# A change to a kernel

A Trainium2 kernel in Tile. Each change is traced through the code before it is run; then its result is given, and at the end why.

## The inputs

From the reference program:

~~~python
kernel_name = 'mk_seq_preln_d1_jaxref_r4_85541d'
_drawn_inputs = setup_inputs
def setup_inputs(seed: int=0):
    np.random.seed(seed)
    _w = jnp.asarray
    def _L0_attn_setup():
        import jax, jax.numpy as jnp
        import numpy as np
        B, T, D, H = (64, 128, 256, 256)
        key = jax.random.key(seed)
        k1, k2, k3 = jax.random.split(key, 3)
        scale = 0.02
        return {'x': jax.random.normal(k1, (B, T, D), dtype=jnp.float32), 'Wi': jax.random.normal(k2, (H, D), dtype=jnp.float32) * scale, 'bi': jnp.zeros((H,), dtype=jnp.float32), 'Wh': jax.random.normal(k3, (H, H), dtype=jnp.float32) * scale, 'bh': jnp.zeros((H,), dtype=jnp.float32)}
    _L0_attn_in = _L0_attn_setup()
    def _L0_ffn_setup():
        import jax, jax.numpy as jnp
        import numpy as np
        B, T, D = (4, 512, 256)
        H, DH, E, SEL = (8, 64, 5, 2)
        def _topk_mask(logits, k):
            _, idx = jax.lax.top_k(logits, k)
            return jnp.sum(jax.nn.one_hot(idx, logits.shape[-1], dtype=logits.dtype), axis=-2)
        key = jax.random.key(seed)
        ks = jax.random.split(key, 7)
        s = 0.02
        x = jax.random.normal(ks[0], (B, T, D), dtype=jnp.float32)
        Wq = jax.random.normal(ks[1], (D, H * DH), dtype=jnp.float32) * s
        Wk = jax.random.normal(ks[2], (D, H * DH), dtype=jnp.float32) * s
        Ws = jax.random.normal(ks[3], (D, H * E), dtype=jnp.float32) * s
        Wd = jax.random.normal(ks[4], (D, H * E), dtype=jnp.float32) * s
        Wv = jax.random.normal(ks[5], (E, D, DH), dtype=jnp.float32) * s
        Wo = jax.random.normal(ks[6], (E, DH, D), dtype=jnp.float32) * s
        return {'x': x, 'Wq': Wq, 'Wk': Wk, 'Ws': Ws, 'Wd': Wd, 'Wv': Wv, 'Wo': Wo}
    _L0_ffn_in = _L0_ffn_setup()
    _d = {'L0_attn_x': _L0_attn_in['x'], 'L0_attn_Wi': _L0_attn_in['Wi'], 'L0_attn_bi': _L0_attn_in['bi'], 'L0_attn_Wh': _L0_attn_in['Wh'], 'L0_attn_bh': _L0_attn_in['bh'], 'L0_ffn_Wq': _L0_ffn_in['Wq'], 'L0_ffn_Wk': _L0_ffn_in['Wk'], 'L0_ffn_Ws': _L0_ffn_in['Ws'], 'L0_ffn_Wd': _L0_ffn_in['Wd'], 'L0_ffn_Wv': _L0_ffn_in['Wv'], 'L0_ffn_Wo': _L0_ffn_in['Wo']}
    _x0 = _d['L0_attn_x']
    _d['L0_attn_x'] = jax.random.normal(jax.random.fold_in(jax.random.key(seed), 1), (2, 2048, 256), dtype=_x0.dtype)
    del _x0
    return _d
def setup_inputs(seed=0):
    import zlib
    import numpy as np
    out = dict(_drawn_inputs(seed))
    spreads = {'L0_attn_bi': (0.0, 0.1), 'L0_attn_bh': (0.0, 0.1)}
    factors = {'L0_ffn_Wq': 8.0,
     'L0_ffn_Wk': 8.0,
     'L0_ffn_Ws': 7.448,
     'L0_ffn_Wd': 5.795,
     'L0_ffn_Wv': 2.752,
     'L0_ffn_Wo': 2.773}
    for name, (base, spread) in spreads.items():
        noise = np.random.default_rng([zlib.crc32(name.encode()), seed]).standard_normal(out[name].shape)
        drawn = base * np.exp(spread * noise) if base else spread * noise
        out[name] = jnp.asarray(drawn.astype(out[name].dtype))
    for name, factor in factors.items():
        out[name] = (out[name] * factor).astype(out[name].dtype)
    return out
~~~

## The kernel

This version passes the check below.

~~~python
from contextlib import ExitStack
import concourse.bass as bass
import concourse.tile as tile
from concourse import mybir
from concourse.masks import make_identity
from concourse._compat import with_exitstack
F32 = mybir.dt.float32
I32 = mybir.dt.int32
AF = mybir.ActivationFunctionType
ALU = mybir.AluOpType
AX = mybir.AxisListType
P = 128
EPS = 1e-5
PSUM = bass.MemoryType.PSUM
@with_exitstack
def rnn_then_switchhead_kernel(
    ctx: ExitStack,
    tc: tile.TileContext,
    x: bass.AP,
    WiT: bass.AP,
    bi: bass.AP,
    WhT: bass.AP,
    bh: bass.AP,
    Wq: bass.AP,
    Wk: bass.AP,
    Ws: bass.AP,
    Wd: bass.AP,
    Wv: bass.AP,
    Wo: bass.AP,
    out: bass.AP,
):
    nc = tc.nc
    B, T, D = x.shape
    E, _, DH = Wv.shape
    H = Wq.shape[1] // DH
    KC = D // P
    NCH = T // P
    NP = H // 2
    QB = 512
    NQ = T // QB
    QS = QB // P
    ED = E * DH
    HE = H * E
    SCALE = float(DH) ** -0.5
    const = ctx.enter_context(tc.tile_pool(name="const", bufs=1))
    keep = ctx.enter_context(tc.tile_pool(name="keep", bufs=1))
    rw = ctx.enter_context(ExitStack())
    rconst = rw.enter_context(tc.tile_pool(name="rconst", bufs=1))
    xt = []
    for c in range(NCH):
        t = rconst.tile([P, B, D], F32, tag=f"x{c}", name=f"x{c}")
        xt.append(t)
    dram = ctx.enter_context(tc.tile_pool(name="dram", bufs=1, space=bass.MemoryType.DRAM))
    x1d = dram.tile([NCH, P, B, D], F32, name="x1d")
    xvd = dram.tile([B, NCH // 4, P, 4, DH, E], F32, name="xvd")
    def load_x(c):
        nc.sync.dma_start(
            out=xt[c], in_=x.rearrange("b (n s) d -> s n b d", s=NCH)[c]
        )
    load_x(0)
    wi = rconst.tile([P, KC, D], F32, name="wi")
    wh = rconst.tile([P, KC, D], F32, name="wh")
    bias = rconst.tile([P, 2, KC], F32, name="bias")
    bsum = rconst.tile([P, KC], F32, name="bsum")
    nc.scalar.dma_start(out=wi, in_=WiT.rearrange("(c p) h -> p c h", p=P))
    nc.scalar.dma_start(out=wh, in_=WhT.rearrange("(c p) h -> p c h", p=P))
    with nc.allow_non_contiguous_dma(reason="two columns of biases"):
        nc.scalar.dma_start(out=bias[:, 0, :], in_=bi.rearrange("(c p) -> p c", p=P))
        nc.scalar.dma_start(out=bias[:, 1, :], in_=bh.rearrange("(c p) -> p c", p=P))
    nc.vector.tensor_tensor(bsum, bias[:, 0, :], bias[:, 1, :], ALU.add)
    ident = const.tile([P, P], F32, name="ident")
    make_identity(nc, ident)
    for c in range(1, NCH):
        load_x(c)
    wsd = const.tile([P, KC, 2 * HE], F32, name="wsd")
    nc.scalar.dma_start(out=wsd[:, :, 0:HE], in_=Ws.rearrange("(c p) g -> p c g", p=P))
    nc.scalar.dma_start(out=wsd[:, :, HE:], in_=Wd.rearrange("(c p) g -> p c g", p=P))
    wq = const.tile([P, KC, H * DH], F32, name="wq")
    wk = const.tile([P, KC, H * DH], F32, name="wk")
    wv = const.tile([P, KC, E, DH], F32, name="wv")
    wo = const.tile([P, (ED + P - 1) // P, D], F32, name="wo")
    nc.sync.dma_start(out=wq, in_=Wq.rearrange("(c p) h -> p c h", p=P))
    nc.sync.dma_start(out=wk, in_=Wk.rearrange("(c p) h -> p c h", p=P))
    for kc in range(KC):
        nc.sync.dma_start(
            out=wv[:, kc], in_=Wv[:, kc * P : (kc + 1) * P, :].rearrange("e p k -> p e k")
        )
    wo_rows = Wo.rearrange("e k d -> (e k) d")
    o_chunks = [(i, min(P, ED - i)) for i in range(0, ED, P)]
    for i, (r0, n) in enumerate(o_chunks):
        nc.sync.dma_start(out=wo[0:n, i, :], in_=wo_rows[r0 : r0 + n, :])
    fold = const.tile([P, DH], F32, name="fold")
    nc.vector.tensor_tensor(fold, ident[:, 0:DH], ident[:, DH:P], ALU.add)
    ones32 = const.tile([P, 32], F32, name="ones32")
    nc.vector.memset(ones32, 1.0)
    lower = const.tile([P, E, E], F32, name="lower")
    nc.vector.memset(lower, 0.0)
    for e in range(1, E):
        nc.vector.memset(lower[:, e, 0:e], 1.0)
    xn2T = keep.tile([P, KC, B, T], F32, name="xn2T")
    gates_all = keep.tile([P, NCH, B, 2 * HE], F32, name="gates_all")
    gates = [gates_all[:, c] for c in range(NCH)]
    def layer_norm(pool, dst, src, nm):
        st = pool.tile([P, B, 6], F32, tag="ln_st", name=f"st{nm}")
        mv = pool.tile([P, B, 2], F32, tag="ln_mv", name=f"mv{nm}")
        for b in range(B):
            nc.vector.bn_stats(st[:, b, :], src[:, b, :])
            nc.vector.bn_aggr(mv[:, b, :], st[:, b, :])
        v = pool.tile([P, B], F32, tag="ln_v", name=f"v{nm}")
        nc.vector.tensor_scalar(v, mv[:, :, 1], EPS, None, ALU.add)
        half = pool.tile([P, B], I32, tag="ln_i", name=f"i{nm}")
        nc.vector.tensor_scalar(half, v.bitcast(I32), 1, None, ALU.logical_shift_right)
        y = pool.tile([P, B], I32, tag="ln_y", name=f"y{nm}")
        nc.vector.tensor_scalar(y, half, -1.0, float(0x5F3759DF), ALU.mult, ALU.add)
        y = y.bitcast(F32)
        for n in range(4):
            a = pool.tile([P, B], F32, tag="ln_a", name=f"a{nm}_{n}")
            nc.vector.scalar_tensor_tensor(a, y, -0.5, y, ALU.mult, ALU.mult)
            h = pool.tile([P, B], F32, tag="ln_h", name=f"h{nm}_{n}")
            nc.vector.tensor_tensor(h, a, v, ALU.mult)
            z = pool.tile([P, B], F32, tag="ln_z", name=f"z{nm}_{n}")
            nc.vector.scalar_tensor_tensor(z, h, 1.5, y, ALU.add, ALU.mult)
            y = z
        for b in range(B):
            nc.vector.tensor_scalar(
                dst[:, b, :],
                src[:, b, :],
                mv[:, b, 0:1],
                y[:, b : b + 1],
                ALU.subtract,
                ALU.mult,
            )
    S = NCH
    NS = P
    rst = rw.enter_context(tc.tile_pool(name="rst", bufs=1))
    xi = rst.tile([P, KC, S, B, NS], F32, name="xi")
    hs = rst.tile([P, KC, S, B, NS], F32, name="hs")
    ends = rst.tile([P, KC, B, NS + 1], F32, name="ends")
    ones = rst.tile([P, 1], F32, name="ones")
    nc.vector.memset(ends, 0.0)
    nc.vector.memset(ones, 1.0)
    with tc.tile_pool(name="prep", bufs=2) as pp, tc.tile_pool(
        name="lna", bufs=3
    ) as lnp, tc.tile_pool(name="ps_xi", bufs=4, space=PSUM) as ps_xi, tc.tile_pool(
        name="ps_t", bufs=2, space=PSUM
    ) as ps_t:
        for c in range(NCH):
            xn = pp.tile([P, B, D], F32, tag="xn", name=f"xn{c}")
            layer_norm(lnp, xn, xt[c], f"a{c}")
            tp = ps_t.tile([P, KC, B, P], F32, tag="tp", name=f"tpa{c}")
            for kc in range(KC):
                for b in range(B):
                    nc.tensor.transpose(
                        tp[:, kc, b, :], xn[:, b, kc * P : (kc + 1) * P], ident
                    )
            xnT = pp.tile([P, KC, B, P], F32, tag="xnT", name=f"xnT{c}")
            nc.vector.tensor_copy(xnT, tp)
            for mc in range(KC):
                px = ps_xi.tile([P, B, P], F32, tag="px", name=f"px{c}_{mc}")
                for kc in range(KC):
                    nc.tensor.matmul(
                        px.rearrange("p b n -> p (b n)"),
                        lhsT=wi[:, kc, mc * P : (mc + 1) * P],
                        rhs=xnT[:, kc].rearrange("p b n -> p (b n)"),
                        start=kc == 0,
                        stop=kc == KC - 1,
                    )
                nc.scalar.activation(
                    xi[:, mc, c], px, AF.Identity, bias=bsum[:, mc : mc + 1]
                )
    TOL = 4 * 2.0**-23
    with tc.tile_pool(name="step", bufs=3) as sp, tc.tile_pool(
        name="ps_h", bufs=1, space=PSUM
    ) as ps_h, tc.tile_pool(name="ps_c", bufs=1, space=PSUM) as ps_c:
        def run(nm, from_zero, keep_states):
            prev = None if from_zero else (lambda kc, b: ends[:, kc, b, 0:NS])
            for s in range(S):
                dst = {}
                if keep_states:
                    h = hs[:, :, s]
                elif s == S - 1:
                    h = ends[:, :, :, 1:]
                else:
                    h = sp.tile([P, KC, B, NS], F32, tag="h", name=f"h{nm}_{s}")
                for b in range(B):
                    if prev is None:
                        for mc in range(KC):
                            nc.scalar.activation(h[:, mc, b, :], xi[:, mc, s, b, :], AF.Tanh)
                        continue
                    ph = [
                        ps_h.tile([P, NS], F32, tag=f"ph{b}_{mc}", name=f"ph{nm}_{s}_{b}_{mc}")
                        for mc in range(KC)
                    ]
                    pre = sp.tile([P, KC, NS], F32, tag=f"pre{b}", name=f"pre{nm}_{s}_{b}")
                    for mc in range(KC):
                        for kc in range(KC):
                            nc.tensor.matmul(
                                ph[mc],
                                lhsT=wh[:, kc, mc * P : (mc + 1) * P],
                                rhs=prev(kc, b),
                                start=kc == 0,
                                stop=kc == KC - 1,
                            )
                        nc.vector.tensor_tensor(
                            pre[:, mc, :], ph[mc], xi[:, mc, s, b, :], ALU.add
                        )
                        nc.scalar.activation(h[:, mc, b, :], pre[:, mc, :], AF.Tanh)
                prev = lambda kc, b, h=h: h[:, kc, b, :]
        run("a", True, False)
        run("b", False, True)
        N = KC * B * NS
        off = sp.tile([P, KC, B, NS], F32, tag="off", bufs=1, name="off")
        nc.vector.tensor_tensor(off, hs[:, :, S - 1], ends[:, :, :, 1:], ALU.subtract)
        good = sp.tile([P, KC, B, NS], F32, tag="good", bufs=1, name="good")
        nc.vector.tensor_scalar(good, off, TOL, None, ALU.is_le)
        nc.vector.scalar_tensor_tensor(good, off, -TOL, good, ALU.is_ge, ALU.mult)
        count = sp.tile([P, 1], F32, tag="count", bufs=1, name="count")
        nc.vector.tensor_reduce(count, good.rearrange("p c b n -> p (c b n)"), AX.X, ALU.add)
        pc = ps_c.tile([1, 1], F32, tag="pc", name="pc")
        nc.tensor.matmul(pc, lhsT=count, rhs=ones, start=True, stop=True)
        again = sp.tile([1, 1], I32, tag="again", bufs=1, name="again")
        nc.vector.tensor_scalar(again, pc, float(P * N) - 0.5, None, ALU.is_lt)
        flag = nc.values_load(again[0:1, 0:1], min_val=0, max_val=1)
        with tc.If(flag > 0):
            with tc.For_i(0, NS - 2, 1):
                nc.vector.tensor_copy(ends[:, :, :, 1:], hs[:, :, S - 1])
                run("c", False, True)
    with tc.tile_pool(name="rnn", bufs=2) as rp, tc.tile_pool(
        name="ln", bufs=3
    ) as lnp, tc.tile_pool(name="ps_tb", bufs=2, space=PSUM) as ps_t, tc.tile_pool(
        name="ps_g", bufs=2, space=PSUM
    ) as ps_g:
        def after(c):
            x1 = xt[c]
            xn = rp.tile([P, B, D], F32, tag="xn2", name=f"xn2_{c}")
            gl = rp.tile([P, B, 2 * HE], F32, tag="gl", name=f"gl{c}")
            def residual():
                tp = ps_t.tile([P, B, KC, P], F32, tag="tp", name=f"tpb{c}")
                for b in range(B):
                    for kc in range(KC):
                        nc.tensor.transpose(
                            tp[:, b, kc, :],
                            hs[:, kc, c, b, :],
                            ident,
                        )
                nc.vector.tensor_tensor(
                    x1, x1, tp.rearrange("p b c d -> p b (c d)"), ALU.add
                )
                nc.sync.dma_start(out=x1d[c], in_=x1)
            def norm():
                layer_norm(lnp, xn, x1, f"b{c}")
            def turn():
                tp = ps_t.tile([P, KC, B, P], F32, tag="tp", name=f"tpc{c}")
                for kc in range(KC):
                    for b in range(B):
                        nc.tensor.transpose(
                            tp[:, kc, b, :], xn[:, b, kc * P : (kc + 1) * P], ident
                        )
                nc.vector.tensor_copy(xn2T[:, :, :, c * P : (c + 1) * P], tp)
            def logits():
                pg = ps_g.tile([P, B, 2 * HE], F32, tag="pg", name=f"pg{c}")
                for b in range(B):
                    for kc in range(KC):
                        nc.tensor.matmul(
                            pg[:, b, :],
                            lhsT=xn2T[:, kc, b, c * P : (c + 1) * P],
                            rhs=wsd[:, kc, :],
                            start=kc == 0,
                            stop=kc == KC - 1,
                        )
                nc.vector.tensor_copy(gl, pg)
            def choose():
                G = B * 2 * H
                g = gl.rearrange("p b (h e) -> p (b h) e", e=E)
                other = g.unsqueeze(2).to_broadcast([P, G, E, E])
                own = g.unsqueeze(3).to_broadcast([P, G, E, E])
                gt = rp.tile([P, G, E, E], F32, tag="gt", bufs=1, name=f"gt{c}")
                eq = rp.tile([P, G, E, E], F32, tag="eq", bufs=1, name=f"eq{c}")
                nc.vector.tensor_tensor(gt, other, own, ALU.is_gt)
                nc.vector.tensor_tensor(eq, other, own, ALU.is_equal)
                eqf = eq.rearrange("p g e f -> p g (e f)")
                nc.vector.tensor_tensor(
                    eqf,
                    eqf,
                    lower.rearrange("p e f -> p (e f)").unsqueeze(1).to_broadcast([P, G, E * E]),
                    ALU.mult,
                )
                nc.vector.tensor_tensor(gt, gt, eq, ALU.add)
                rank = rp.tile([P, G, E], F32, tag="rank", name=f"rank{c}")
                nc.vector.tensor_reduce(rank, gt, AX.X, ALU.add)
                nc.vector.tensor_scalar(
                    gates[c].rearrange("p b (h e) -> p (b h) e", e=E),
                    rank,
                    1.5,
                    None,
                    ALU.is_lt,
                )
                sg = rp.tile([P, B, HE], F32, tag="sg", name=f"sg{c}")
                nc.scalar.activation(sg, gl[:, :, 0:HE], AF.Sigmoid)
                nc.vector.tensor_tensor(
                    gates[c][:, :, 0:HE], gates[c][:, :, 0:HE], sg, ALU.mult
                )
            return [residual, norm, turn, logits, choose]
        for c in range(NCH):
            for f in after(c):
                f()
    rw.close()
    U_T = NCH // 4
    LAG = U_T + 2
    RING = 2 * (LAG + 1) + 2
    big = ctx.enter_context(tc.tile_pool(name="big", bufs=1))
    ap = ctx.enter_context(tc.tile_pool(name="attn", bufs=2))
    ps_s = ctx.enter_context(tc.tile_pool(name="ps_s", bufs=2, space=PSUM))
    ps_o = ctx.enter_context(tc.tile_pool(name="ps_o", bufs=1, space=PSUM))
    ps_m = ctx.enter_context(tc.tile_pool(name="ps_m", bufs=2, space=PSUM))
    def misc(shape, nm):
        return ps_m.tile(shape, F32, tag="m", name=nm)
    heads = [(b, h) for b in range(B) for h in range(H)]
    units = [(i, n) for i in range(len(heads)) for n in range(NQ)]
    NT = len(units) * U_T
    k_of, v_of, q_of, xq_of, y_of = {}, {}, {}, {}, {}
    ring, m_of, mm_of, mx_of, top_of, o_of, den_of = {}, {}, {}, {}, {}, {}, {}
    HC = NCH // 2
    def keys(i, part):
        b, h = heads[i]
        if part == 0:
            k_of[i] = ap.tile([P, HC, P], F32, tag="k", name=f"k{i}")
        pk = misc([P, HC // 2, P], f"pk{i}_{part}")
        c0 = part * HC
        xc = xn2T[:, :, b, :].rearrange("p k (c o n) -> p k c o n", o=2, n=P)
        for kc in range(KC):
            for o in range(2):
                nc.tensor.matmul(
                    pk[o * DH : (o + 1) * DH],
                    lhsT=wk[:, kc, h * DH : (h + 1) * DH],
                    rhs=xc[:, kc, c0 // 2 : (c0 + HC) // 2, o, :],
                    start=kc == 0,
                    stop=kc == KC - 1,
                )
        nc.scalar.copy(k_of[i][:, c0 // 2 : (c0 + HC) // 2, :], pk)
    def queries(i, part):
        b, h = heads[i]
        pq = misc([P, QB], f"pq{i}_{part}")
        for kc in range(KC):
            for o in range(2):
                n = 2 * part + o
                nc.tensor.matmul(
                    pq[o * DH : (o + 1) * DH, :],
                    lhsT=wq[:, kc, h * DH : (h + 1) * DH],
                    rhs=xn2T[:, kc, b, n * QB : (n + 1) * QB],
                    start=kc == 0,
                    stop=kc == KC - 1,
                )
        q = ap.tile([P, QB], F32, tag="q", name=f"q{i}_{part}")
        qs = ap.tile([P, QB], F32, tag="qs", name=f"qs{i}_{part}")
        nc.scalar.mul(q, pq, SCALE)
        nc.sync.dma_start(out=qs[0:DH, :], in_=q[DH:P, :])
        nc.sync.dma_start(out=qs[DH:P, :], in_=q[0:DH, :])
        q_of[i, 2 * part] = (q, qs)
        q_of[i, 2 * part + 1] = (qs, q)
    def experts(b, c):
        if c % 4 == 0:
            xq_of["x", b] = ap.tile([P, 4, DH, E], F32, tag="xw", bufs=1, name=f"xw{b}_{c}")
        pv = misc([P, E, DH], f"pv{b}_{c}")
        for kc in range(KC):
            nc.tensor.matmul(
                pv.rearrange("p e k -> p (e k)"),
                lhsT=xn2T[:, kc, b, c * P : (c + 1) * P],
                rhs=wv[:, kc].rearrange("p e k -> p (e k)"),
                start=kc == 0,
                stop=kc == KC - 1,
            )
        nc.scalar.copy(xq_of["x", b][:, c % 4], pv.rearrange("p e k -> p k e"))
        if c % 4 == 3:
            nc.sync.dma_start(out=xvd[b, c // 4], in_=xq_of["x", b])
    def fetch(i, part):
        xq = ap.tile([P, 4, DH, E], F32, tag="xq", bufs=1, name=f"xq{i}_{part}")
        nc.sync.dma_start(out=xq, in_=xvd[heads[i][0], part])
        xq_of[i, part] = xq
    def mix(i, part):
        b, h = heads[i]
        if part == 0:
            v_of[i] = ap.tile([P, NCH, DH], F32, tag="v", name=f"v{i}")
        w = gates_all[:, 4 * part : 4 * part + 4, b, h * E : (h + 1) * E]
        pr = ap.tile([P, 4, DH, E], F32, tag="pr", bufs=1, name=f"pr{i}_{part}")
        nc.vector.tensor_tensor(
            pr, xq_of.pop((i, part)), w.unsqueeze(2).to_broadcast([P, 4, DH, E]), ALU.mult
        )
        xq_of["p", i, part] = pr
    def mix_sum(i, part):
        pr = xq_of.pop(("p", i, part))
        nc.vector.tensor_reduce(v_of[i][:, 4 * part : 4 * part + 4, :], pr, AX.X, ALU.add)
    def scores(t):
        i, n = units[t // HC]
        c = t % HC
        ss = ps_s.tile([P, 2, QB], F32, tag="s", name=f"s{t}")
        for o in range(2):
            half = slice(o * DH, (o + 1) * DH)
            nc.tensor.matmul(
                ss[:, o, :],
                lhsT=k_of[i][half, c, :],
                rhs=q_of[i, n][o][half, :],
                start=True,
                stop=True,
            )
        return ss
    def stage(t, ss):
        p = ap.tile([P, 2, QB], F32, tag="p", bufs=RING, name=f"p{t}")
        nc.scalar.copy(p, ss)
        ring[t] = p
    def largest(t, ss):
        u, c = t // HC, t % HC
        if c == 0:
            return
        if c == 1:
            m_of[u] = ap.tile([P, 2, QB], F32, tag="mx", bufs=1, name=f"m{u}")
        nc.vector.tensor_tensor(m_of[u], ss, ring[t - 1] if c == 1 else m_of[u], ALU.max)
        if c == HC - 1:
            mm_of[u] = ap.tile([P, QB], F32, tag="mm", bufs=1, name=f"mm{u}")
            m = m_of.pop(u)
            nc.vector.tensor_tensor(mm_of[u], m[:, 0, :], m[:, 1, :], ALU.max)
    def turn_max(u):
        pm = misc([P, QS, P], f"pm{u}")
        mm = mm_of.pop(u)
        for s in range(QS):
            nc.tensor.transpose(pm[:, s, :], mm[:, s * P : (s + 1) * P], ident)
        mx_of[u] = (pm, ap.tile([P, QS], F32, tag="mq", name=f"mq{u}"))
    def reduce_max(u):
        pm, mq = mx_of[u]
        nc.vector.tensor_reduce(mq, pm, AX.X, ALU.max)
    def spread_max(u):
        _, mq = mx_of.pop(u)
        pt = misc([P, QS, P], f"pt{u}")
        for s in range(QS):
            nc.tensor.transpose(pt[:, s, :], mq[:, s : s + 1].to_broadcast([P, P]), ident)
        top_of[u] = ap.tile([P, QB], F32, tag="top", name=f"top{u}")
        nc.scalar.copy(top_of[u], pt.rearrange("p s q -> p (s q)"))
    def subtract(t):
        u, c = t // HC, t % HC
        p = ring[t]
        nc.gpsimd.tensor_tensor(
            p, p, top_of[u].unsqueeze(1).to_broadcast([P, 2, QB]), ALU.subtract
        )
    def exponential(t):
        nc.scalar.activation(ring[t], ring[t], AF.Exp)
    def products(t):
        u, c = t // HC, t % HC
        i, _ = units[u]
        if c == 0:
            o_of[u] = ps_o.tile([P, QB], F32, tag="o", name=f"o{u}")
        for o in range(2):
            nc.tensor.matmul(
                o_of[u][o * DH : (o + 1) * DH, :],
                lhsT=v_of[i][:, 2 * c + o, :],
                rhs=ring[t][:, o, :],
                start=c == 0,
                stop=c == HC - 1,
            )
    def sums(t):
        u, c = t // HC, t % HC
        if c == 0:
            den_of[u] = ps_o.tile([P, QB], F32, tag="d", name=f"d{u}")
        for g in range(4):
            nc.tensor.matmul(
                den_of[u][32 * g : 32 * (g + 1), :],
                lhsT=ones32,
                rhs=ring[t + g // 2][:, g % 2, :],
                start=c == 0,
                stop=c == HC - 2,
                tile_position=(0, 32 * g),
            )
        ring.pop(t)
        ring.pop(t + 1)
    def take(u):
        os = ap.tile([P, QB], F32, tag="os", bufs=1, name=f"os{u}")
        nc.scalar.copy(os, o_of.pop(u))
        o_of["s", u] = os
    def take_sums(u):
        ds = ap.tile([P, QB], F32, tag="ds", bufs=1, name=f"ds{u}")
        nc.scalar.copy(ds, den_of.pop(u))
        den_of["s", u] = ds
    def close(u):
        i, n = units[u]
        b, h = heads[i]
        os, ds = o_of.pop(("s", u)), den_of.pop(("s", u))
        pd = misc([P, QS, P], f"pd{u}")
        for s in range(QS):
            nc.tensor.transpose(pd[:, s, :], ds[:, s * P : (s + 1) * P], ident)
        po = misc([P, QS, DH], f"po{u}")
        for s in range(QS):
            nc.tensor.matmul(
                po[:, s, :], lhsT=os[:, s * P : (s + 1) * P], rhs=fold, start=True, stop=True
            )
        den = ap.tile([P, QS], F32, tag="den", name=f"den{u}")
        nc.vector.tensor_reduce(
            den, pd.rearrange("p s (g r) -> p s g r", r=32)[:, :, :, 0], AX.X, ALU.add
        )
        rec = ap.tile([P, QS], F32, tag="rec", name=f"rec{u}")
        nc.vector.reciprocal(rec, den)
        mask = gates_all[:, n * QS : (n + 1) * QS, b, HE + h * E : HE + (h + 1) * E]
        mr = ap.tile([P, QS, E], F32, tag="mr", name=f"mr{u}")
        nc.vector.tensor_tensor(
            mr, mask, rec.unsqueeze(2).to_broadcast([P, QS, E]), ALU.mult
        )
        if h == 0:
            y_of[b, n] = ap.tile([P, QS, E, DH], F32, tag="y", bufs=NQ, name=f"y{b}_{n}")
        y = y_of[b, n]
        pr = y if h == 0 else ap.tile([P, QS, E, DH], F32, tag="pro", bufs=1, name=f"pro{u}")
        nc.vector.tensor_tensor(
            pr,
            po.unsqueeze(2).to_broadcast([P, QS, E, DH]),
            mr.unsqueeze(3).to_broadcast([P, QS, E, DH]),
            ALU.mult,
        )
        o_of["p", u] = (y, pr)
    def gather(u):
        y, pr = o_of.pop(("p", u))
        if y is not pr:
            nc.vector.tensor_tensor(y, y, pr, ALU.add)
    yT_of = {}
    def turn_out(b, c):
        yf = y_of[b, c // QS][:, c % QS].rearrange("p e k -> p (e k)")
        py = misc([P, len(o_chunks), P], f"py{b}_{c}")
        for k, (r0, m) in enumerate(o_chunks):
            nc.tensor.transpose(py[0:m, k, :], yf[:, r0 : r0 + m], ident)
        yT = ap.tile([P, len(o_chunks), P], F32, tag="yT", bufs=1, name=f"yT{b}_{c}")
        full = sum(m == P for _, m in o_chunks)
        nc.scalar.copy(yT[:, 0:full, :], py[:, 0:full, :])
        for k, (r0, m) in enumerate(o_chunks):
            if m < P:
                nc.scalar.copy(yT[0:m, k, :], py[0:m, k, :])
        z = ap.tile([P, D], F32, tag="z", name=f"z{b}_{c}")
        nc.sync.dma_start(out=z, in_=x1d[c, :, b, :])
        yT_of[b, c] = (yT, z)
    def project_out(b, c):
        yT, z = yT_of.pop((b, c))
        pz = misc([P, D], f"pz{b}_{c}")
        for k, (r0, m) in enumerate(o_chunks):
            nc.tensor.matmul(
                pz,
                lhsT=yT[0:m, k, :],
                rhs=wo[0:m, k, :],
                start=k == 0,
                stop=k == len(o_chunks) - 1,
            )
        nc.vector.tensor_tensor(z, pz, z, ALU.add)
        nc.sync.dma_start(out=out[b].rearrange("(n s) d -> s n d", s=NCH)[c], in_=z)
    before, behind = {}, {}
    def at(table, T, f, *a):
        table.setdefault(T, []).append(lambda: f(*a))
    H_T = NQ * U_T
    for i, (b, h) in enumerate(heads):
        T0 = i * H_T
        if i > 0:
            at(before, T0 - 2 * U_T + 1, keys, i, 0)
            at(before, T0 - 2 * U_T + 3, queries, i, 0)
            at(before, T0 - U_T + 1, keys, i, 1)
        at(before, T0 + 1, queries, i, 1)
        for part in range(4):
            T = T0 + U_T * (part - 3) if i > 0 else T0 + part
            at(behind if i > 0 else before, T - 1 if i > 0 else T, fetch, i, part)
            at(behind, T, mix, i, part)
            at(before, T + 1, mix_sum, i, part)
        if h == H - 3 and b + 1 < B:
            for c in range(NCH):
                at(behind, T0 + c, experts, b + 1, c)
    for u, (i, n) in enumerate(units):
        b, h = heads[i]
        T1 = (u + 1) * U_T
        at(before, T1, turn_max, u)
        at(before, T1, reduce_max, u)
        at(behind, T1, spread_max, u)
        at(behind, T1 + LAG, close, u)
        at(before, T1 + LAG + 1, gather, u)
        if h == H - 1:
            for s in range(QS):
                at(behind, T1 + LAG + 1 + s, turn_out, b, n * QS + s)
                at(before, T1 + LAG + 2 + s, project_out, b, n * QS + s)
    with tc.manual_schedule():
        keys(0, 0)
        queries(0, 0)
        keys(0, 1)
        for c in range(NCH):
            experts(0, c)
        for T in range(NT + LAG + U_T + 4):
            new = [t for t in (2 * T, 2 * T + 1) if T < NT]
            sub = [t for t in (2 * (T - LAG + 1), 2 * (T - LAG + 1) + 1) if 0 <= t < 2 * NT]
            old = [t for t in (2 * (T - LAG), 2 * (T - LAG) + 1) if 0 <= t < 2 * NT]
            u_old = (T - LAG) // U_T - 1
            done = (T - LAG) % U_T == 0 and 0 <= u_old < len(units)
            if done:
                take(u_old)
            if old:
                exponential(old[1])
            for t in new:
                ss = scores(t)
                stage(t, ss)
                largest(t, ss)
            if done:
                take_sums(u_old)
            for t in sub:
                subtract(t)
            for f in before.pop(T, []):
                f()
            for t in old:
                products(t)
            if old:
                sums(old[0])
            if sub:
                exponential(sub[0])
            for f in behind.pop(T, []):
                f()
        assert not before and not behind
def kernel(
    L0_attn_x,
    L0_attn_Wi,
    L0_attn_bi,
    L0_attn_Wh,
    L0_attn_bh,
    L0_ffn_Wq,
    L0_ffn_Wk,
    L0_ffn_Ws,
    L0_ffn_Wd,
    L0_ffn_Wv,
    L0_ffn_Wo,
):
    import numpy as np
    import concourse.bacc as bacc
    from concourse.bass_utils import run_bass_kernel_spmd
    ins = {
        "x": L0_attn_x,
        "WiT": np.asarray(L0_attn_Wi).T,
        "bi": L0_attn_bi,
        "WhT": np.asarray(L0_attn_Wh).T,
        "bh": L0_attn_bh,
        "Wq": L0_ffn_Wq,
        "Wk": L0_ffn_Wk,
        "Ws": L0_ffn_Ws,
        "Wd": L0_ffn_Wd,
        "Wv": L0_ffn_Wv,
        "Wo": L0_ffn_Wo,
    }
    nc = bacc.Bacc("TRN2", target_bir_lowering=False, num_devices=1)
    arrays, args = {}, []
    for name, a in ins.items():
        a = np.ascontiguousarray(a)
        arrays[f"in_{name}"] = a
        args.append(
            nc.dram_tensor(f"in_{name}", a.shape, mybir.dt.from_np(a.dtype), kind="ExternalInput").ap()
        )
    o = nc.dram_tensor("out_0", tuple(L0_attn_x.shape), F32, kind="ExternalOutput").ap()
    with tile.TileContext(nc) as tc:
        rnn_then_switchhead_kernel(tc, *args, o)
    r = run_bass_kernel_spmd(nc, [arrays], core_ids=[0])
    return r.results[0]["out_0"]
~~~

## The check

Each version is built for the chip and then run in the instruction-level simulator with its race detector on. The run must end, and the outputs must be finite and agree with the reference within bounds. A version can fail by a data race, a semaphore race, a deadlock, NaN or inf, wrong values, a read of memory that it has not written, or a refusal by the build. The simulator fills memory that was never written with NaN and refuses most reads of bytes that still belong to an earlier tile. Tile gives a tile its slot at its first write; tiles of one tag take their slots in the order in which the code first writes them, while other ready work may be reordered; a deadlock over slots is found when the kernel is built. The race detector takes semaphore waits and drains, with what follows from them, as order. Queue order serves between TensorE's matmuls and transposes, except in the row-tile case below; on another engine it does not order a compute instruction's write after an earlier compute instruction's read, whatever the distance. It also counts as data races, when nothing orders them, two engines on one PSUM bank and 32-partition quadrant, reads included; two matmuls from different row tiles of one tiling mode into one bank and quadrant; and two Pool instructions in which different Q7 cores both read or both write the same 16 partitions, the cores being counted from each operand's start partition. A wait on an engine's compute instruction covers its earlier compute instructions. Most reads of SBUF or PSUM bytes last written under another tensor's name are refused, padding included.

## Change 1, to the kernel above

~~~diff
--- before.py
+++ after.py
@@ -93,43 +93,58 @@
     nc.vector.tensor_tensor(fold, ident[:, 0:DH], ident[:, DH:P], ALU.add)
     ones32 = const.tile([P, 32], F32, name="ones32")
     nc.vector.memset(ones32, 1.0)
-    lower = const.tile([P, E, E], F32, name="lower")
-    nc.vector.memset(lower, 0.0)
-    for e in range(1, E):
-        nc.vector.memset(lower[:, e, 0:e], 1.0)
+    ramp = const.tile([P, E], F32, name="ramp")
+    for e in range(E):
+        nc.vector.memset(ramp[:, e : e + 1], float(e))
     xn2T = keep.tile([P, KC, B, T], F32, name="xn2T")
     gates_all = keep.tile([P, NCH, B, 2 * HE], F32, name="gates_all")
-    gates = [gates_all[:, c] for c in range(NCH)]
-    def layer_norm(pool, dst, src, nm):
-        st = pool.tile([P, B, 6], F32, tag="ln_st", name=f"st{nm}")
-        mv = pool.tile([P, B, 2], F32, tag="ln_mv", name=f"mv{nm}")
-        for b in range(B):
-            nc.vector.bn_stats(st[:, b, :], src[:, b, :])
-            nc.vector.bn_aggr(mv[:, b, :], st[:, b, :])
-        v = pool.tile([P, B], F32, tag="ln_v", name=f"v{nm}")
+    def stats(pool, mv, src, nm):
+        st = pool.tile([P, 6], F32, tag="ln_st", name=f"st{nm}")
+        nc.vector.bn_stats(st, src)
+        nc.vector.bn_aggr(mv, st)
+    def scales(pool, mv, n, nm):
+        neg = pool.tile([P, n], F32, tag=f"ln_m{n}", name=f"m{nm}")
+        nc.vector.tensor_scalar(neg, mv[:, :, 0], -1.0, None, ALU.mult)
+        v = pool.tile([P, n], F32, tag=f"ln_v{n}", name=f"v{nm}")
         nc.vector.tensor_scalar(v, mv[:, :, 1], EPS, None, ALU.add)
-        half = pool.tile([P, B], I32, tag="ln_i", name=f"i{nm}")
+        half = pool.tile([P, n], I32, tag=f"ln_i{n}", name=f"i{nm}")
         nc.vector.tensor_scalar(half, v.bitcast(I32), 1, None, ALU.logical_shift_right)
-        y = pool.tile([P, B], I32, tag="ln_y", name=f"y{nm}")
+        y = pool.tile([P, n], I32, tag=f"ln_y{n}", name=f"y{nm}")
         nc.vector.tensor_scalar(y, half, -1.0, float(0x5F3759DF), ALU.mult, ALU.add)
         y = y.bitcast(F32)
-        for n in range(4):
-            a = pool.tile([P, B], F32, tag="ln_a", name=f"a{nm}_{n}")
+        for k in range(4):
+            a = pool.tile([P, n], F32, tag=f"ln_a{n}", name=f"a{nm}_{k}")
             nc.vector.scalar_tensor_tensor(a, y, -0.5, y, ALU.mult, ALU.mult)
-            h = pool.tile([P, B], F32, tag="ln_h", name=f"h{nm}_{n}")
+            h = pool.tile([P, n], F32, tag=f"ln_h{n}", name=f"h{nm}_{k}")
             nc.vector.tensor_tensor(h, a, v, ALU.mult)
-            z = pool.tile([P, B], F32, tag="ln_z", name=f"z{nm}_{n}")
+            z = pool.tile([P, n], F32, tag=f"ln_z{n}", name=f"z{nm}_{k}")
             nc.vector.scalar_tensor_tensor(z, h, 1.5, y, ALU.add, ALU.mult)
             y = z
-        for b in range(B):
-            nc.vector.tensor_scalar(
-                dst[:, b, :],
-                src[:, b, :],
-                mv[:, b, 0:1],
-                y[:, b : b + 1],
-                ALU.subtract,
-                ALU.mult,
-            )
+        return neg, y
+    def normalize(dst, src, neg, y, k):
+        nc.gpsimd.tensor_scalar(
+            dst, src, neg[:, k : k + 1], y[:, k : k + 1], ALU.add, ALU.mult
+        )
+    def choose(pool, gl, b, c0, n, nm):
+        g = gl.rearrange("p c (h e) -> p (c h) e", e=E)
+        G = n * 2 * H
+        rank = pool.tile([P, n, 2 * HE], F32, tag=f"rank{n}", bufs=1, name=f"rank{nm}")
+        r = rank.rearrange("p c (h e) -> p (c h) e", e=E)
+        nc.vector.tensor_copy(r, ramp.unsqueeze(1).to_broadcast([P, G, E]))
+        for d in range(1, E):
+            a = pool.tile([P, G, E - d], F32, tag=f"later{n}", bufs=2 if n > 4 else 1, name=f"lt{nm}_{d}")
+            nc.vector.tensor_tensor(a, g[:, :, d:E], g[:, :, 0 : E - d], ALU.is_gt)
+            nc.gpsimd.tensor_tensor(r[:, :, 0 : E - d], r[:, :, 0 : E - d], a, ALU.add)
+            nc.gpsimd.tensor_tensor(r[:, :, d:E], r[:, :, d:E], a, ALU.subtract)
+        sg = pool.tile([P, n, HE], F32, tag=f"sg{n}", bufs=1, name=f"sg{nm}")
+        nc.scalar.activation(sg, gl[:, :, 0:HE], AF.Exp, scale=-1.0)
+        nc.vector.tensor_scalar(sg, sg, 1.0, None, ALU.add)
+        nc.vector.reciprocal(sg, sg)
+        ga = gates_all[:, c0 : c0 + n, b, :]
+        nc.vector.tensor_scalar(ga[:, :, HE:], rank[:, :, HE:], 1.5, None, ALU.is_lt)
+        nc.vector.scalar_tensor_tensor(
+            ga[:, :, 0:HE], rank[:, :, 0:HE], 1.5, sg, ALU.is_lt, ALU.mult
+        )
     S = NCH
     NS = P
     rst = rw.enter_context(tc.tile_pool(name="rst", bufs=1))
@@ -139,35 +154,44 @@
     ones = rst.tile([P, 1], F32, name="ones")
     nc.vector.memset(ends, 0.0)
     nc.vector.memset(ones, 1.0)
-    with tc.tile_pool(name="prep", bufs=2) as pp, tc.tile_pool(
+    with tc.tile_pool(name="prep", bufs=3) as pp, tc.tile_pool(
         name="lna", bufs=3
     ) as lnp, tc.tile_pool(name="ps_xi", bufs=4, space=PSUM) as ps_xi, tc.tile_pool(
-        name="ps_t", bufs=2, space=PSUM
+        name="ps_t", bufs=3, space=PSUM
     ) as ps_t:
-        for c in range(NCH):
-            xn = pp.tile([P, B, D], F32, tag="xn", name=f"xn{c}")
-            layer_norm(lnp, xn, xt[c], f"a{c}")
-            tp = ps_t.tile([P, KC, B, P], F32, tag="tp", name=f"tpa{c}")
-            for kc in range(KC):
+        c0 = 0
+        for n in (1, 1, 2, 4, 4, 4):
+            mv = pp.tile([P, n * B, 2], F32, tag=f"mv{n}", name=f"mva{c0}")
+            for c in range(c0, c0 + n):
                 for b in range(B):
-                    nc.tensor.transpose(
-                        tp[:, kc, b, :], xn[:, b, kc * P : (kc + 1) * P], ident
+                    stats(lnp, mv[:, (c - c0) * B + b, :], xt[c][:, b, :], f"a{c}_{b}")
+            neg, y = scales(lnp, mv, n * B, f"a{c0}")
+            for c in range(c0, c0 + n):
+                xn = pp.tile([P, B, D], F32, tag="xn", name=f"xn{c}")
+                for b in range(B):
+                    normalize(xn[:, b, :], xt[c][:, b, :], neg, y, (c - c0) * B + b)
+                tp = ps_t.tile([P, KC, B, P], F32, tag="tp", name=f"tpa{c}")
+                for kc in range(KC):
+                    for b in range(B):
+                        nc.tensor.transpose(
+                            tp[:, kc, b, :], xn[:, b, kc * P : (kc + 1) * P], ident
+                        )
+                xnT = pp.tile([P, KC, B, P], F32, tag="xnT", name=f"xnT{c}")
+                nc.scalar.copy(xnT, tp)
+                for mc in range(KC):
+                    px = ps_xi.tile([P, B, P], F32, tag="px", name=f"px{c}_{mc}")
+                    for kc in range(KC):
+                        nc.tensor.matmul(
+                            px.rearrange("p b n -> p (b n)"),
+                            lhsT=wi[:, kc, mc * P : (mc + 1) * P],
+                            rhs=xnT[:, kc].rearrange("p b n -> p (b n)"),
+                            start=kc == 0,
+                            stop=kc == KC - 1,
+                        )
+                    nc.scalar.activation(
+                        xi[:, mc, c], px, AF.Identity, bias=bsum[:, mc : mc + 1]
                     )
-            xnT = pp.tile([P, KC, B, P], F32, tag="xnT", name=f"xnT{c}")
-            nc.vector.tensor_copy(xnT, tp)
-            for mc in range(KC):
-                px = ps_xi.tile([P, B, P], F32, tag="px", name=f"px{c}_{mc}")
-                for kc in range(KC):
-                    nc.tensor.matmul(
-                        px.rearrange("p b n -> p (b n)"),
-                        lhsT=wi[:, kc, mc * P : (mc + 1) * P],
-                        rhs=xnT[:, kc].rearrange("p b n -> p (b n)"),
-                        start=kc == 0,
-                        stop=kc == KC - 1,
-                    )
-                nc.scalar.activation(
-                    xi[:, mc, c], px, AF.Identity, bias=bsum[:, mc : mc + 1]
-                )
+            c0 += n
     TOL = 4 * 2.0**-23
     with tc.tile_pool(name="step", bufs=3) as sp, tc.tile_pool(
         name="ps_h", bufs=1, space=PSUM
@@ -226,84 +250,53 @@
                 nc.vector.tensor_copy(ends[:, :, :, 1:], hs[:, :, S - 1])
                 run("c", False, True)
     with tc.tile_pool(name="rnn", bufs=2) as rp, tc.tile_pool(
-        name="ln", bufs=3
-    ) as lnp, tc.tile_pool(name="ps_tb", bufs=2, space=PSUM) as ps_t, tc.tile_pool(
-        name="ps_g", bufs=2, space=PSUM
-    ) as ps_g:
-        def after(c):
-            x1 = xt[c]
-            xn = rp.tile([P, B, D], F32, tag="xn2", name=f"xn2_{c}")
-            gl = rp.tile([P, B, 2 * HE], F32, tag="gl", name=f"gl{c}")
-            def residual():
+        name="ln", bufs=2
+    ) as lnp, tc.tile_pool(name="ps_tb", bufs=3, space=PSUM) as ps_t, tc.tile_pool(
+        name="ps_tc", bufs=2, space=PSUM
+    ) as ps_c, tc.tile_pool(name="ps_g", bufs=2, space=PSUM) as ps_g:
+        GC = NCH // 2
+        for g in range(2):
+            mv = rp.tile([P, GC, 2], F32, tag="mv", name=f"mvb{g}")
+            for k in range(GC):
+                c = g * GC + k
                 tp = ps_t.tile([P, B, KC, P], F32, tag="tp", name=f"tpb{c}")
                 for b in range(B):
                     for kc in range(KC):
+                        nc.tensor.transpose(tp[:, b, kc, :], hs[:, kc, c, b, :], ident)
+                nc.vector.tensor_tensor(
+                    xt[c], xt[c], tp.rearrange("p b c d -> p b (c d)"), ALU.add
+                )
+                nc.sync.dma_start(out=x1d[c], in_=xt[c])
+                stats(lnp, mv[:, k, :], xt[c][:, 0, :], f"b{c}")
+            neg, y = scales(lnp, mv, GC, f"b{g}")
+            gl = rp.tile([P, GC, 2 * HE], F32, tag="gl", name=f"gl{g}")
+            for k in range(0, GC, 2):
+                c = g * GC + k
+                xn = rp.tile([P, 2, D], F32, tag="xn2", name=f"xn2_{c}")
+                tp = ps_c.tile([P, KC, 2, P], F32, tag="tc", name=f"tpc{c}")
+                for o in range(2):
+                    normalize(xn[:, o, :], xt[c + o][:, 0, :], neg, y, k + o)
+                    for kc in range(KC):
                         nc.tensor.transpose(
-                            tp[:, b, kc, :],
-                            hs[:, kc, c, b, :],
-                            ident,
+                            tp[:, kc, o, :], xn[:, o, kc * P : (kc + 1) * P], ident
                         )
-                nc.vector.tensor_tensor(
-                    x1, x1, tp.rearrange("p b c d -> p b (c d)"), ALU.add
+                nc.scalar.copy(
+                    xn2T[:, :, 0, c * P : (c + 2) * P], tp.rearrange("p k o n -> p k (o n)")
                 )
-                nc.sync.dma_start(out=x1d[c], in_=x1)
-            def norm():
-                layer_norm(lnp, xn, x1, f"b{c}")
-            def turn():
-                tp = ps_t.tile([P, KC, B, P], F32, tag="tp", name=f"tpc{c}")
-                for kc in range(KC):
-                    for b in range(B):
-                        nc.tensor.transpose(
-                            tp[:, kc, b, :], xn[:, b, kc * P : (kc + 1) * P], ident
-                        )
-                nc.vector.tensor_copy(xn2T[:, :, :, c * P : (c + 1) * P], tp)
-            def logits():
-                pg = ps_g.tile([P, B, 2 * HE], F32, tag="pg", name=f"pg{c}")
-                for b in range(B):
+                if k % 4 == 0:
+                    pg = ps_g.tile([P, 4, 2 * HE], F32, tag="pg", name=f"pg{c}")
+                for o in range(2):
                     for kc in range(KC):
                         nc.tensor.matmul(
-                            pg[:, b, :],
-                            lhsT=xn2T[:, kc, b, c * P : (c + 1) * P],
+                            pg[:, k % 4 + o, :],
+                            lhsT=xn2T[:, kc, 0, (c + o) * P : (c + o + 1) * P],
                             rhs=wsd[:, kc, :],
                             start=kc == 0,
                             stop=kc == KC - 1,
                         )
-                nc.vector.tensor_copy(gl, pg)
-            def choose():
-                G = B * 2 * H
-                g = gl.rearrange("p b (h e) -> p (b h) e", e=E)
-                other = g.unsqueeze(2).to_broadcast([P, G, E, E])
-                own = g.unsqueeze(3).to_broadcast([P, G, E, E])
-                gt = rp.tile([P, G, E, E], F32, tag="gt", bufs=1, name=f"gt{c}")
-                eq = rp.tile([P, G, E, E], F32, tag="eq", bufs=1, name=f"eq{c}")
-                nc.vector.tensor_tensor(gt, other, own, ALU.is_gt)
-                nc.vector.tensor_tensor(eq, other, own, ALU.is_equal)
-                eqf = eq.rearrange("p g e f -> p g (e f)")
-                nc.vector.tensor_tensor(
-                    eqf,
-                    eqf,
-                    lower.rearrange("p e f -> p (e f)").unsqueeze(1).to_broadcast([P, G, E * E]),
-                    ALU.mult,
-                )
-                nc.vector.tensor_tensor(gt, gt, eq, ALU.add)
-                rank = rp.tile([P, G, E], F32, tag="rank", name=f"rank{c}")
-                nc.vector.tensor_reduce(rank, gt, AX.X, ALU.add)
-                nc.vector.tensor_scalar(
-                    gates[c].rearrange("p b (h e) -> p (b h) e", e=E),
-                    rank,
-                    1.5,
-                    None,
-                    ALU.is_lt,
-                )
-                sg = rp.tile([P, B, HE], F32, tag="sg", name=f"sg{c}")
-                nc.scalar.activation(sg, gl[:, :, 0:HE], AF.Sigmoid)
-                nc.vector.tensor_tensor(
-                    gates[c][:, :, 0:HE], gates[c][:, :, 0:HE], sg, ALU.mult
-                )
-            return [residual, norm, turn, logits, choose]
-        for c in range(NCH):
-            for f in after(c):
-                f()
+                if k % 4 == 2:
+                    nc.scalar.copy(gl[:, k - 2 : k + 2, :], pg)
+            choose(rp, gl, 0, g * GC, GC, f"b{g}")
     rw.close()
     U_T = NCH // 4
     LAG = U_T + 2
@@ -359,8 +352,6 @@
         q_of[i, 2 * part] = (q, qs)
         q_of[i, 2 * part + 1] = (qs, q)
     def experts(b, c):
-        if c % 4 == 0:
-            xq_of["x", b] = ap.tile([P, 4, DH, E], F32, tag="xw", bufs=1, name=f"xw{b}_{c}")
         pv = misc([P, E, DH], f"pv{b}_{c}")
         for kc in range(KC):
             nc.tensor.matmul(
@@ -370,9 +361,9 @@
                 start=kc == 0,
                 stop=kc == KC - 1,
             )
-        nc.scalar.copy(xq_of["x", b][:, c % 4], pv.rearrange("p e k -> p k e"))
-        if c % 4 == 3:
-            nc.sync.dma_start(out=xvd[b, c // 4], in_=xq_of["x", b])
+        xw = ap.tile([P, DH, E], F32, tag="xw", name=f"xw{b}_{c}")
+        nc.scalar.copy(xw, pv.rearrange("p e k -> p k e"))
+        nc.sync.dma_start(out=xvd[b, c // 4, :, c % 4], in_=xw)
     def fetch(i, part):
         xq = ap.tile([P, 4, DH, E], F32, tag="xq", bufs=1, name=f"xq{i}_{part}")
         nc.sync.dma_start(out=xq, in_=xvd[heads[i][0], part])
@@ -545,6 +536,38 @@
             )
         nc.vector.tensor_tensor(z, pz, z, ALU.add)
         nc.sync.dma_start(out=out[b].rearrange("(n s) d -> s n d", s=NCH)[c], in_=z)
+    late = {}
+    def load_late(b, c):
+        late["x", c] = ap.tile([P, D], F32, tag="xl", name=f"xl{b}_{c}_{len(late)}")
+        nc.sync.dma_start(out=late["x", c], in_=x1d[c, :, b, :])
+    def stats_late(b, c):
+        if c == 0:
+            late["mv"] = ap.tile([P, NCH, 2], F32, tag="mvl", bufs=1, name=f"mvl{b}")
+        stats(ap, late["mv"][:, c, :], late["x", c], f"l{b}_{c}")
+    def scales_late(b):
+        late["s"] = scales(ap, late["mv"], NCH, f"l{b}")
+    def normalize_late(b, c):
+        normalize(late["x", c], late["x", c], *late["s"], c)
+    def turn_late(b, c):
+        tp = misc([P, KC, P], f"tpl{b}_{c}")
+        for kc in range(KC):
+            nc.tensor.transpose(tp[:, kc, :], late["x", c][:, kc * P : (kc + 1) * P], ident)
+        nc.scalar.copy(xn2T[:, :, b, c * P : (c + 1) * P], tp)
+    def logits_late(b, c):
+        if c % 4 == 0:
+            late["g"] = ap.tile([P, 4, 2 * HE], F32, tag="gll", bufs=1, name=f"gll{b}_{c}")
+        pg = misc([P, 2 * HE], f"pgl{b}_{c}")
+        for kc in range(KC):
+            nc.tensor.matmul(
+                pg,
+                lhsT=xn2T[:, kc, b, c * P : (c + 1) * P],
+                rhs=wsd[:, kc, :],
+                start=kc == 0,
+                stop=kc == KC - 1,
+            )
+        nc.scalar.copy(late["g"][:, c % 4, :], pg)
+    def choose_late(b, c):
+        choose(ap, late["g"], b, c, 4, f"l{b}_{c}")
     before, behind = {}, {}
     def at(table, T, f, *a):
         table.setdefault(T, []).append(lambda: f(*a))
@@ -557,13 +580,36 @@
             at(before, T0 - U_T + 1, keys, i, 1)
         at(before, T0 + 1, queries, i, 1)
         for part in range(4):
-            T = T0 + U_T * (part - 3) if i > 0 else T0 + part
-            at(behind if i > 0 else before, T - 1 if i > 0 else T, fetch, i, part)
-            at(behind, T, mix, i, part)
-            at(before, T + 1, mix_sum, i, part)
+            if i == 0:
+                at(before, part + 1, fetch, i, part)
+                at(behind, part + 1, mix, i, part)
+                at(behind, part + 1, mix_sum, i, part)
+            else:
+                T = T0 + U_T * (part - 3)
+                at(behind, T - 1, fetch, i, part)
+                at(behind, T, mix, i, part)
+                at(before, T + 1, mix_sum, i, part)
+        if i == 0:
+            for c in range(NCH):
+                at(before, c // 4, experts, b, c)
         if h == H - 3 and b + 1 < B:
             for c in range(NCH):
                 at(behind, T0 + c, experts, b + 1, c)
+    for b in range(1, B):
+        T0 = (b - 1) * H * H_T + LAG
+        for c in range(NCH):
+            at(behind, T0 + c, load_late, b, c)
+            at(behind, T0 + c + 1, stats_late, b, c)
+        T0 += NCH + 2
+        at(behind, T0, scales_late, b)
+        for c in range(NCH):
+            T = T0 + 2 * c
+            at(behind, T, load_late, b, c)
+            at(behind, T + 1, normalize_late, b, c)
+            at(behind, T + 2, turn_late, b, c)
+            at(before, T + 4, logits_late, b, c)
+            if c % 4 == 3:
+                at(behind, T + 4, choose_late, b, c - 3)
     for u, (i, n) in enumerate(units):
         b, h = heads[i]
         T1 = (u + 1) * U_T
@@ -580,8 +626,6 @@
         keys(0, 0)
         queries(0, 0)
         keys(0, 1)
-        for c in range(NCH):
-            experts(0, c)
         for T in range(NT + LAG + U_T + 4):
             new = [t for t in (2 * T, 2 * T + 1) if T < NT]
             sub = [t for t in (2 * (T - LAG + 1), 2 * (T - LAG + 1) + 1) if 0 <= t < 2 * NT]
~~~

### Trace

1. The hunks in order, with B=2, NCH=16, KC=2, E=5, HE=40, U_T=4, LAG=6, RING=16, H_T=16.
   - Constants: `lower` goes; `ramp` [128,5] comes.
   - `layer_norm` splits into `stats`, `scales` and `normalize` (the last on GpSimd), with tags `ln_*{n}`. `choose` now uses pairwise ranks, tags `rank`, `later`, `sg`.
   - Preparation runs in groups 1,1,2,4,4,4; pool bufs are 3, and PSUM is 4+3 banks.
   - The post-RNN phase handles only batch 0 in attention form, in two groups of 8 chunks; PSUM is 3+2+2 banks.
   - `experts`: `xw` becomes [128,64,5] with 2 slots and one store per chunk.
   - New `*_late` helpers serve batch 1 with tags `xl`, `mvl`, `gll`.
   - Schedule: for head 0, `fetch`, `mix` and `mix_sum` move one step later, to `part + 1`; `experts(0, c)` moves to `before` at T=c//4; the late work is added.

2. Is the new rank right? `r` starts at e. For a pair (i, i+d), `a` is 1 when the later logit is greater; then r[i] gains 1 and r[i+d] loses 1. So r[j] is the number of earlier logits at least as large plus the number of later ones that are greater. `is_lt` 1.5 keeps two, with ties going to the lower index, as `lower` did. Over d=1..4 the widths are 4,3,2,1, and every pair appears once.

3. Operands of the new GpSimd work: `r`, `a`, `xn`, `xt`, `late["x", c]`, `neg` and `y` are all in SBUF, and every operand starts at partition 0. The Trainium skill gives core k partitions 16k to 16k+15 in each instruction, so the in-place updates stay on their own core. `rank` is written in full by `tensor_copy` first, and PSUM is not touched.

4. Normalisation: `neg` holds minus the mean, so `ALU.add` then `ALU.mult` by `y` gives (x-mean)*rstd. In `scales` the z tag takes slots s0,s1,s0,s1 with two buffers, and only the previous `y` is live when `z` is written. In the preparation the group sizes add to 1+1+2+4+4+4=16. Each group's `normalize` calls come before the next group's `scales` in the code, so the slots free in time.

5. Post-RNN groups: at k=0 `pg` is created and slices 0,1 are filled; k=2 fills 2,3 and copies to `gl[:, 0:4]`; k=4 starts a new `pg`, and k=6 copies to `gl[:, 4:8]`. Each accumulation group finishes both kc before the next starts, so a later bank-wide clearing of bits harms no open sum. All 16 chunks of `xn2T` batch 0 and of `gates_all` batch 0 get written.

6. Space in the attention phase, in bytes per partition.
   - const: 512+640+4096+4096+2560+3072+256+128+32 = 15392. keep: 32768+10240 = 43008.
   - attn without the new tags: k 8192, q 4096, qs 4096, xw 2560, xq 5120, v 8192, pr 5120, p 65536, mx 4096, mm 2048, top 4096, os 2048, ds 2048, y 20480, pro 5120, yT 1536, z 2048, and mq, den, rec, mr 384: 146816.
   - New: xl 2048, mvl 128, gll 1280, ln_st 64, seven ln tags 896, rank4 1280, later4 1024, sg4 640: 7360.
   - Total 212576, against 208 KiB = 212992. It fits with 416 bytes left by this count; the skill's figure is approximate, so a small doubt remains.

7. Late chain for b=1: loads at T=6+c, stats one later, `scales_late` at T=24. In the second pass load is at 24+2c, normalize at +1, turn at +2. With two `xl` slots, `load_late(c+1)` shares T with `turn_late(c)` and is listed after it. The last logits come at T=24+30+4=58. `experts(1, ·)` begins at head 5, T=80, and head 8 starts at T=128. All writers precede their readers.

8. Head 0 values: `experts(0, 0..3)` runs in `before` at T=0, and `fetch(0,0)` reads `xvd[0,0]` in `before` at T=1. Part 3 is written at T=3 and fetched at T=4. `products(0)` starts at T=6, after `mix_sum(0,3)` at T=4. The data order is sound.

9. Do the slots agree with that move? `xq` has `bufs=1`, as has `pr`. Head 1 has T0=16, and part 0 gives T=16+4*(0-3)=4, so `at(behind, T - 1, fetch, i, part)` puts `fetch(1,0)` in `behind` at T=3, with `mix(1,0)` in `behind` at T=4. The run by hand:
   - T=2 before: fetch(0,1); behind: mix(0,1), mix_sum(0,1).
   - T=3 before: fetch(0,2); behind: mix(0,2), mix_sum(0,2), then fetch(1,0), which takes the only `xq` slot.
   - T=4 before: fetch(0,3), which needs that same slot; behind: mix(0,3), mix_sum(0,3), mix(1,0).
   The slot holding xq(1,0) is freed only by its reader, mix(1,0). So fetch(0,3) waits on mix(1,0). mix(0,3) reads xq(0,3), and in code order it precedes mix(1,0) on VectorE. That closes a cycle.

10. Could reordering break the cycle by running mix(1,0) first? It writes pr(1,0), also of a one-slot tag, and first writes of a tag follow the code: pr(0,3) comes before pr(1,0). pr(0,3) is written by mix(0,3), which needs xq(0,3). So the cycle holds whatever other work moves. Nor can fetch(0,3) go ahead of fetch(1,0), since both write tag `xq` and code order fixes them. In the earlier version head 0 fetched part 3 and mixed it at T=3, listed ahead of fetch(1,0); the one-step delay removed exactly that order.

11. The remaining change in `experts`: `xw` is filled by one copy and stored by its own DMA, with two slots; nothing waits backwards.

12. Weighing: the arithmetic, operands and late chain hold, and space is tight but sums below the limit. The one-slot `xq` interleaving of heads 0 and 1 is a cycle certain on every schedule, and it should be found while slots are assigned at build time, before any value is computed. The forecast is a deadlock.

Verdict before the run: it deadlocks (chance of passing: 3 in 100).

### Result

The version deadlocked.

~~~text
DeadlockException: Deadlock detected!
Tile xq0_3_2487 (needed by I-2488, InstDMACopy from kernel.py::369) is waiting for a slot of tag 'xq' of pool 'attn' (bufs=1); all of that tag's slots are held by xq1_0_2473.
Tile s12_2526 (needed by I-2527, InstMatmult from kernel.py::390) is waiting for a slot of tag 's' of pool 'ps_s' (bufs=2); all of that tag's slots are held by s10_2509, s11_2515.
If the tiles on a line above must be live at the same time, raise bufs= for their tag or give some of them another tag.
  line 696, in kernel: with tile.TileContext(nc) as tc:
~~~

## Trying a fix

Steps 9 and 10 found this fault: xq0_3 is fetch(0,3)'s tile and xq1_0 is fetch(1,0)'s, on the single slot of 'xq'. The s12 line follows, since largest(10) and largest(11) are queued on VectorE behind mix(0,3). A repair must list fetch(1,0) after mix(0,3).

~~~diff
--- before.py
+++ after.py
@@ -587,5 +587,5 @@
             else:
                 T = T0 + U_T * (part - 3)
-                at(behind, T - 1, fetch, i, part)
+                at(behind, T, fetch, i, part)
                 at(behind, T, mix, i, part)
                 at(before, T + 1, mix_sum, i, part)
~~~

In behind at T=4 head 0's entries come first, so the order is mix(0,3), mix_sum(0,3), fetch(1,0), mix(1,0), and each xq tile is read before the next is written. Later parts are four steps apart. No tile is added, so step 6's 212576 bytes stand. The late chain, which the deadlock hid, is the remaining risk; slot orders for xl, gll and misc recount cleanly, so a pass is likely. Chance of passing: 82 in 100.

The patched version passed the check.

The run confirms that the patch cures the deadlock, that the tiles fit and that the late chain holds; the patched version was not run on a chip. "must list fetch(1,0) after mix(0,3)" overstates it: `fetch(0,3)` before `fetch(1,0)`, with `mix(0,3)` before `mix(1,0)`, is enough. The patch gives up the one-step lead of `fetch` for heads 1 to 15; only head 1, part 0 needed the move.

## Why change 1 failed

The rule that decides the case comes from the check's text: a tile takes its slot at its first write, and the tiles of one tag are first written in code order. A fetch into a one-slot tag must therefore not be listed ahead of another fetch of that tag whose reader has to run before its own reader. The original kernel was protected by fetching and mixing head 0's part 3 at T=3, both listed ahead of head 1's first fetch.

On a chip. The build stops while the instructions are being ordered, so no program exists and nothing reaches a chip.

The trace in hindsight. The forecast of a deadlock was right. Step 9 decided it by writing out T=3 and T=4 for the one-slot tag, and step 10 closed the escape by reordering with the one-slot `pr`.

Recounting step 6 gives 15392, 43008, 146816 and 7360, total 212576, under 212992. Its doubt about space is settled by the patched version, which keeps the same tiles and passed. The rank, `xn2T` and late-chain steps concern lines that the patch leaves alone.

Step 1 has one slip: `mix_sum` for head 0 did not move one step later, since it already stood at `part + 1` and went only from `before` to `behind` there.

To carry over. When a change shifts a tile's first write or last read in a hand-written schedule, list the first writes and last reads of its tag in code order, count them against `bufs`, and check that the reader which must free a slot does not itself wait, directly or through other work, for the tile that needs it.
